# Attention phase: router transposes, logits staging and projection evacuation rescheduled at the end of each sequence's turn

A Trainium2 kernel in raw Bass, reviewed for correctness before it was run.

## The reference

~~~python
import numpy as np
import jax
import jax.numpy as jnp
def _softmax(x, axis=-1):
    return jax.nn.softmax(x, axis=axis)
def _gelu(x):
    return jax.nn.gelu(x, approximate=True)
def _silu(x):
    return jax.nn.silu(x)
def _sigmoid(x):
    return jax.nn.sigmoid(x)
def _layernorm(x, axis=-1, eps=1e-05):
    m = jnp.mean(x, axis=axis, keepdims=True)
    v = jnp.var(x, axis=axis, keepdims=True)
    return (x - m) / jnp.sqrt(v + eps)
def _scatter_add(tgt, idx, src, axis=0):
    return tgt.at[idx].add(src)
def _segment_sum(src, seg, n):
    return jax.ops.segment_sum(src, seg, n)
kernel_name = 'mk_sandwich_d1_jaxref_r4_866f90'
def setup_inputs(seed: int=0):
    np.random.seed(seed)
    _w = jnp.asarray
    def _L0_attn_setup():
        import jax, jax.numpy as jnp
        import numpy as np
        H = 16
        D_MODEL = 512
        HEAD_DIM = D_MODEL // H
        B, S = (4, 512)
        key = jax.random.key(seed)
        ks = jax.random.split(key, 9)
        std = D_MODEL ** (-0.5)
        hidden_states = jax.random.normal(ks[0], (B, S, D_MODEL), dtype=jnp.float32)
        q_w = jax.random.normal(ks[1], (H * HEAD_DIM, D_MODEL), dtype=jnp.float32) * std
        k_w = jax.random.normal(ks[2], (HEAD_DIM, D_MODEL), dtype=jnp.float32) * std
        v_w = jax.random.normal(ks[3], (HEAD_DIM, D_MODEL), dtype=jnp.float32) * std
        o_w = jax.random.normal(ks[4], (D_MODEL, H * HEAD_DIM), dtype=jnp.float32) * std
        q_b = jnp.zeros((H * HEAD_DIM,), dtype=jnp.float32)
        k_b = jnp.zeros((HEAD_DIM,), dtype=jnp.float32)
        v_b = jnp.zeros((HEAD_DIM,), dtype=jnp.float32)
        o_b = jnp.zeros((D_MODEL,), dtype=jnp.float32)
        return {'hidden_states': hidden_states, 'q_w': q_w, 'q_b': q_b, 'k_w': k_w, 'k_b': k_b, 'v_w': v_w, 'v_b': v_b, 'o_w': o_w, 'o_b': o_b}
    _L0_attn_in = _L0_attn_setup()
    def _L0_ffn_setup():
        import jax, jax.numpy as jnp
        import numpy as np
        E = 8
        TOP_K = 2
        H = 512
        I_MOE = 352
        I_SH = 1408
        B, S = (2, 512)
        def _moe_forward(hidden_states, router_weight, gate_up_proj, down_proj, sh_gate_w, sh_up_w, sh_down_w, shared_gate_w):
            b, s, h = hidden_states.shape
            x = hidden_states.reshape(-1, h)
            shared = jnp.einsum('ti,hi->th', jax.nn.silu(x @ sh_gate_w.T) * (x @ sh_up_w.T), sh_down_w)
            logits = x @ router_weight.T
            probs = jax.nn.softmax(logits.astype(jnp.float32), axis=-1)
            top_v, top_i = jax.lax.top_k(probs, TOP_K)
            top_v = top_v / top_v.sum(axis=-1, keepdims=True)
            combine = (jax.nn.one_hot(top_i, E, dtype=top_v.dtype) * top_v[..., None]).sum(axis=1)
            out = jnp.zeros_like(x)
            for e in range(E):
                gu = x @ gate_up_proj[e].T
                gate, up = (gu[:, :I_MOE], gu[:, I_MOE:])
                cur = jax.nn.silu(gate) * up @ down_proj[e].T
                out = out + cur * combine[:, e:e + 1]
            out = out + jax.nn.sigmoid(x @ shared_gate_w.T) * shared
            return out.reshape(b, s, h)
        key = jax.random.key(seed)
        ks = jax.random.split(key, 8)
        scale = 0.02
        return {'hidden_states': jax.random.normal(ks[0], (B, S, H), dtype=jnp.float32), 'router_weight': jax.random.normal(ks[1], (E, H), dtype=jnp.float32) * scale, 'gate_up_proj': jax.random.normal(ks[2], (E, 2 * I_MOE, H), dtype=jnp.float32) * scale, 'down_proj': jax.random.normal(ks[3], (E, H, I_MOE), dtype=jnp.float32) * scale, 'sh_gate_w': jax.random.normal(ks[4], (I_SH, H), dtype=jnp.float32) * scale, 'sh_up_w': jax.random.normal(ks[5], (I_SH, H), dtype=jnp.float32) * scale, 'sh_down_w': jax.random.normal(ks[6], (H, I_SH), dtype=jnp.float32) * scale, 'shared_gate_w': jax.random.normal(ks[7], (1, H), dtype=jnp.float32) * scale}
    _L0_ffn_in = _L0_ffn_setup()
    _d = {'L0_attn_hidden_states': _L0_attn_in['hidden_states'], 'L0_attn_q_w': _L0_attn_in['q_w'], 'L0_attn_q_b': _L0_attn_in['q_b'], 'L0_attn_k_w': _L0_attn_in['k_w'], 'L0_attn_k_b': _L0_attn_in['k_b'], 'L0_attn_v_w': _L0_attn_in['v_w'], 'L0_attn_v_b': _L0_attn_in['v_b'], 'L0_attn_o_w': _L0_attn_in['o_w'], 'L0_attn_o_b': _L0_attn_in['o_b'], 'L0_ffn_router_weight': _L0_ffn_in['router_weight'], 'L0_ffn_gate_up_proj': _L0_ffn_in['gate_up_proj'], 'L0_ffn_down_proj': _L0_ffn_in['down_proj'], 'L0_ffn_sh_gate_w': _L0_ffn_in['sh_gate_w'], 'L0_ffn_sh_up_w': _L0_ffn_in['sh_up_w'], 'L0_ffn_sh_down_w': _L0_ffn_in['sh_down_w'], 'L0_ffn_shared_gate_w': _L0_ffn_in['shared_gate_w']}
    _x0 = _d['L0_attn_hidden_states']
    _d['L0_attn_hidden_states'] = jax.random.normal(jax.random.fold_in(jax.random.key(seed), 1), (8, 512, 512), dtype=_x0.dtype)
    del _x0
    return _d
def reference(L0_attn_hidden_states, L0_attn_q_w, L0_attn_q_b, L0_attn_k_w, L0_attn_k_b, L0_attn_v_w, L0_attn_v_b, L0_attn_o_w, L0_attn_o_b, L0_ffn_router_weight, L0_ffn_gate_up_proj, L0_ffn_down_proj, L0_ffn_sh_gate_w, L0_ffn_sh_up_w, L0_ffn_sh_down_w, L0_ffn_shared_gate_w):
    def _L0_attn_ref(hidden_states, q_w, q_b, k_w, k_b, v_w, v_b, o_w, o_b):
        import jax, jax.numpy as jnp
        import numpy as np
        H = 16
        D_MODEL = 512
        HEAD_DIM = D_MODEL // H
        B, S = (4, 512)
        b, s, _ = hidden_states.shape
        q = (hidden_states @ q_w.T + q_b).reshape(b, s, H, HEAD_DIM)
        k = hidden_states @ k_w.T + k_b
        v = hidden_states @ v_w.T + v_b
        scores = jnp.einsum('bqhd,bkd->bhqk', q, k) / HEAD_DIM ** 0.5
        causal = jnp.triu(jnp.ones((s, s), dtype=bool), k=1)
        scores = jnp.where(causal[None, None], -jnp.inf, scores)
        attn = jax.nn.softmax(scores.astype(jnp.float32), axis=-1).astype(q.dtype)
        out = jnp.einsum('bhqk,bkd->bqhd', attn, v).reshape(b, s, H * HEAD_DIM)
        return out @ o_w.T + o_b
    def _L0_ffn_ref(hidden_states, router_weight, gate_up_proj, down_proj, sh_gate_w, sh_up_w, sh_down_w, shared_gate_w):
        import jax, jax.numpy as jnp
        import numpy as np
        E = 8
        TOP_K = 2
        H = 512
        I_MOE = 352
        I_SH = 1408
        B, S = (2, 512)
        def _moe_forward(hidden_states, router_weight, gate_up_proj, down_proj, sh_gate_w, sh_up_w, sh_down_w, shared_gate_w):
            b, s, h = hidden_states.shape
            x = hidden_states.reshape(-1, h)
            shared = jnp.einsum('ti,hi->th', jax.nn.silu(x @ sh_gate_w.T) * (x @ sh_up_w.T), sh_down_w)
            logits = x @ router_weight.T
            probs = jax.nn.softmax(logits.astype(jnp.float32), axis=-1)
            top_v, top_i = jax.lax.top_k(probs, TOP_K)
            top_v = top_v / top_v.sum(axis=-1, keepdims=True)
            combine = (jax.nn.one_hot(top_i, E, dtype=top_v.dtype) * top_v[..., None]).sum(axis=1)
            out = jnp.zeros_like(x)
            for e in range(E):
                gu = x @ gate_up_proj[e].T
                gate, up = (gu[:, :I_MOE], gu[:, I_MOE:])
                cur = jax.nn.silu(gate) * up @ down_proj[e].T
                out = out + cur * combine[:, e:e + 1]
            out = out + jax.nn.sigmoid(x @ shared_gate_w.T) * shared
            return out.reshape(b, s, h)
        return _moe_forward(hidden_states, router_weight, gate_up_proj, down_proj, sh_gate_w, sh_up_w, sh_down_w, shared_gate_w)
    x = L0_attn_hidden_states
    x = x + _layernorm(_L0_attn_ref(_layernorm(x, axis=-1), L0_attn_q_w, L0_attn_q_b, L0_attn_k_w, L0_attn_k_b, L0_attn_v_w, L0_attn_v_b, L0_attn_o_w, L0_attn_o_b), axis=-1)
    x = x + _layernorm(_L0_ffn_ref(_layernorm(x, axis=-1), L0_ffn_router_weight, L0_ffn_gate_up_proj, L0_ffn_down_proj, L0_ffn_sh_gate_w, L0_ffn_sh_up_w, L0_ffn_sh_down_w, L0_ffn_shared_gate_w), axis=-1)
    return x
_drawn_inputs = setup_inputs
def setup_inputs(seed=0):
    import zlib
    import numpy as np
    out = dict(_drawn_inputs(seed))
    spreads = {'L0_attn_q_b': (0.0, 0.1),
     'L0_attn_k_b': (0.0, 0.1),
     'L0_attn_v_b': (0.0, 0.1),
     'L0_attn_o_b': (0.0, 0.1)}
    factors = {}
    for name, (base, spread) in spreads.items():
        noise = np.random.default_rng([zlib.crc32(name.encode()), seed]).standard_normal(out[name].shape)
        drawn = base * np.exp(spread * noise) if base else spread * noise
        out[name] = jnp.asarray(drawn.astype(out[name].dtype))
    for name, factor in factors.items():
        out[name] = (out[name] * factor).astype(out[name].dtype)
    return out
~~~

## The kernel before

This version passed the check below.

Parts that the change does not touch are left out, as marked.

~~~python
import concourse.bass as bass
from concourse import mybir
from contextlib import ExitStack
F32 = mybir.dt.float32
F32R = mybir.dt.float32r
BF16 = mybir.dt.bfloat16
I32 = mybir.dt.int32
U32 = mybir.dt.uint32
ALU = mybir.AluOpType
ACT = mybir.ActivationFunctionType
AX_X = mybir.AxisListType.X
P = 128
S = 512
NB = 8
D = 512
C = D // P
QT = S // P
H = 16
HD = D // H
HG = P // HD
E = 8
R = E + 1
EPS = 1e-5
SCALE = float(HD) ** -0.5
MASKED = -3.0e38
I_MOE = 352
I_SH = 1408
TS = 512
NTT = NB * QT
NT = (2 * NB * S + E * (TS - 1)) // TS
SC = NT * TS // P
PASSES = ((0, 0), (0, 1), (1, 0))
MAGIC = float(0x5F3759DF - (1 << 22))
NEWTON = 3
# ... lines 35 to 41 left out
class InverseStd:
    STEPS = 4 * NEWTON + 1
# ... lines 44 to 96 left out
def build_attention(nc, x, wq, wvk, wo, wr, qb, vkb, ob, x1_out, xn_out, logits, idf, idb, mask, norm_constants):
    ctx = ExitStack()
    with ctx:
        def sb(name, shape, dt=F32):
            return ctx.enter_context(nc.sbuf_tensor("at_" + name, shape, dt))
        def sem(name):
            return ctx.enter_context(nc.semaphore("at_" + name))
# ... lines 104 to 120 left out
        Qs = sb("Qs", [3 * HD, H, S], F32R)
        Ks = sb("Ks", [3 * HD, S], F32R)
        V = sb("V", [P, QT, HD])
        ones_f = sb("ones_f", [P, QT, HD])
        PW = QT * (QT + 1) // 2 * P
        minus_max = [sb(f"minus_max{r}", [P, QT, P], F32R) for r in range(3)]
        PT = [sb(f"PT{r}", [P, HG, PW]) for r in range(2)]
        OT = [sb(f"OT{j}", [P, C, S], F32R) for j in range(2)]
        nmax = sb("nmax", [P, 3, QT])
        over_sum, mixed_f = sb("over_sum", [P, S]), sb("mixed_f", [P, S])
        ones = sb("ones", [P, P], F32R)
        norm = [InverseStd(nc, sb, sem, f"_{of}", norm_constants) for of in ("x", "projection", "x1")]
        lgT = y[0:R, 0, :]
        bank = [ctx.enter_context(nc.psum_tensor(f"at_bank{i}", [P, 512], F32)) for i in range(8)]
        S_ps, T_ps = bank[0:3], bank[4:7]
        sum_ps, A_ps = bank[3], bank[7]
        X_ps = bank[0:4]
        O_ps = [bank[4], bank[5], bank[6], bank[7]]
        w_in, w_split = sem("w_in"), sem("w_split")
        b_in = sem("b_in")
        x_in_s, x_res_s = sem("x_in_s"), sem("x_res_s")
        q_moved = [sem(f"q_moved{c}") for c in range(C)]
        q_spilled = [sem(f"q_spilled{c}") for c in range(C)]
        k_moved = sem("k_moved")
        q_dram = nc.dram_tensor("q_dram", (2, C, P, S), F32, kind="Internal").ap()
        x1_stored, xn_stored = sem("x1_stored"), sem("xn_stored")
        scores, shifted, summed, mixed, projected = (sem("scores"), sem("shifted"), sem("summed"), sem("mixed"),
                                                     sem("projected"))
        xT1_ps, qkv_ps, v_ps, xT2_ps = sem("xT1_ps"), sem("qkv_ps"), sem("v_ps"), sem("xT2_ps")
        rt_ps, lg_ps = sem("rt_ps"), sem("lg_ps")
        halved, inverted, mixed_taken = sem("halved"), sem("inverted"), sem("mixed_taken")
        max_ready, xT1_lo, xT2_lo, OT_lo = sem("max_ready"), sem("xT1_lo"), sem("xT2_lo"), sem("OT_lo")
        qkv_lo, v_ready, y_ready, lg_ready = sem("qkv_lo"), sem("v_ready"), sem("y_ready"), sem("lg_ready")
        pt_ready, xT1_hi, xT2_hi, OT_hi = sem("pt_ready"), sem("xT1_hi"), sem("xT2_hi"), sem("OT_hi")
        qkv_hi, x_normed, y_normed, xn_ready, lgT_ready = (sem("qkv_hi"), sem("x_normed"), sem("y_normed"),
                                                           sem("xn_ready"), sem("lgT_ready"))
        x1_ready, diagonal_ready, ones_ready = sem("x1_ready"), sem("diagonal_ready"), sem("ones_ready")
        S_UNITS = [((2, 0), (0, (QT - 1) * P)), ((3, 0),), ((1, 0),)]
        T_UNITS = [((0, 0),), ((3, 0), (1, P)), ((2, 0),)]
        TOFF = [0, (QT + 1) * P, 2 * QT * P, QT * P]
        TFROM = [0, QT * P, 2 * QT * P]
        TW = [QT * P, QT * P, 2 * P]
        UNIT_PS = [S_ps[0], S_ps[1], S_ps[2], S_ps[0], S_ps[1]]
        AV_STEP = [HG * g + HG + 2 for g in range(C)]
# ... lines 165 to 173 left out
        def _(sp):
# ... lines 175 to 182 left out
            def store_x1(n):
                sp.wait_ge(x1_ready, QT * n + QT)
                sp.dma_start(seq(x1_out, n), y[:]).then_inc(x1_stored, 16)
            def store_xn(n):
                sp.wait_ge(xn_ready, QT * n + QT)
                sp.dma_start(seq(xn_out, n), xn2[:]).then_inc(xn_stored, 16)
            def move_qkv(n):
# ... lines 190 to 206 left out
            sp.dma_start(x_res[:], seq(x, 0)).then_inc(x_res_s, 16)
            def turn(b, first, last):
                if not last:
                    sp.wait_ge(xT1_ps, C * b + C)
                    sp.dma_start(x_in[:], seq(x, b + 1)).then_inc(x_in_s, 16)
                if not first:
                    sp.wait_ge(x1_ready, QT * b)
                    sp.dma_start(x_res[:], seq(x, b)).then_inc(x_res_s, 16)
                    store_x1(b - 1)
                if not last:
                    sp.wait_ge(shifted, 3 * H * b + 3 * H)
                    move_qkv(b + 1)
                if not first:
                    store_xn(b - 1)
            turns(sp, turn)
            store_x1(NB - 1)
            store_xn(NB - 1)
            sp.wait_ge(x1_stored, 16 * NB)
            sp.wait_ge(xn_stored, 16 * NB)
        @block.tensor
        def _(pe):
            def split_product(out, w, x_, cols, xcols):
                n = 0
                for c in range(C):
                    for i, j in PASSES:
                        last = nc.tensor.matmul(out, w[i][:, c, cols], x_[j][:, c, xcols],
                                                start=(n == 0), stop=(n == 3 * C - 1))
                        n += 1
                return last
            def transpose_x(src, c, out, done):
                for t in range(QT):
                    last = nc.tensor.transpose(out[:, t * P:(t + 1) * P], src[:, t, c * P:(c + 1) * P], idf[:])
                last.then_inc(done, 1)
            def project_qkv(n, u, start=False):
# ... lines 241 to 246 left out
                if u == 0:
                    last = split_product(S_ps[0][0:2 * HD, :], wvk_s, xT, slice(0, 2 * HD), slice(0, S))
                else:
                    last = split_product(UNIT_PS[u][:], wq_s, xT, slice((u - 1) * P, u * P), slice(0, S))
                last.then_inc(qkv_ps, 1)
            def transpose_v(n):
                pe.wait_ge(pt_ready, 3 * H * n)
                pe.wait_ge(qkv_lo, 5 * n + 1)
                for j in range(QT):
                    last = nc.tensor.matmul(T_ps[0][:, j * HD:(j + 1) * HD], vk[0:HD, j * P:(j + 1) * P],
                                            idf[0:HD, 0:HD], start=True, stop=True)
                last.then_inc(v_ps, 1)
            pe.wait_ge(ones_ready, 2)
            pe.wait_ge(x_normed, QT)
            for c in range(C):
                transpose_x(x_in, c, X_ps[c], xT1_ps)
            for u in range(5):
                project_qkv(0, u, True)
            transpose_v(0)
            def transpose_xn(n, chunks):
                pe.wait_ge(xn_ready, QT * n + QT)
                for c in chunks:
                    transpose_x(xn2, c, X_ps[c], xT2_ps)
            def route(n):
                pe.wait_ge(xT2_lo, C * n + C)
                split_product(S_ps[0][0:R, :], wr_s, xT, slice(0, R), slice(0, S)).then_inc(rt_ps, 1)
                pe.wait_ge(lgT_ready, n + 1)
                for t in range(QT):
                    last = nc.tensor.matmul(S_ps[2][:, t * R:(t + 1) * R], lgT[:, t * P:(t + 1) * P],
                                            idf[0:R, 0:R], start=True, stop=True)
                last.then_inc(lg_ps, 1)
            def over_keys(weights, out, g):
                for j in range(QT):
                    for k in range(HG):
                        last = nc.tensor.matmul(out[HD * k:HD * k + HD, j * P:S], weights[:, j, :],
                                                PT[g % 2][:, k, TOFF[j]:TOFF[j] + (QT - j) * P],
                                                start=(j == 0), stop=(j == QT - 1), tile_position=(0, HD * k))
                return last
            def turn(b, first, last):
                for s in range(H + 3):
                    if s < H:
                        if s == 0:
                            pe.wait_ge(k_moved, 48 * b + 48)
                            pe.wait_ge(v_ready, b + 1)
                            if not first:
                                pe.wait_ge(lg_ready, b - 1)
                        if s % HG == 0:
                            pe.wait_ge(q_moved[s // HG], 48 * b + 48)
                        for u, tiles in enumerate(S_UNITS):
                            if s > 0:
                                pe.wait_ge(max_ready, 3 * H * b + 3 * (s - 1) + u + 1)
                            for i, col in tiles:
                                n = (i + 1) * P
                                nc.tensor.matmul(S_ps[u][:, col:col + n], Qs[:, s, i * P:(i + 1) * P], Ks[:, 0:n],
                                                 start=((i, col) == tiles[0]), stop=False)
                            i, col = tiles[0]
                            nc.tensor.matmul(S_ps[u][:, col + i * P:col + (i + len(tiles)) * P], idb[:, 0, :],
                                             mask[:, 0:len(tiles), :].rearrange("p t k -> p (t k)"),
                                             start=False, stop=True).then_inc(scores, 1)
                    if s == H and not last:
                        pe.wait_ge(x_normed, QT * b + 2 * QT)
                        pe.wait_ge(max_ready, 3 * H * b + 3 * H)
                        for c in range(C):
                            if c == C - 1:
                                pe.wait_ge(inverted, QT * (C * b + C - 1))
                            transpose_x(x_in, c, X_ps[c], xT1_ps)
                    if 2 <= s < H + 2:
                        h = s - 2
                        pe.wait_ge(diagonal_ready, H * b + h + 1)
                        for tb, tiles in enumerate(T_UNITS):
                            if h > 0:
                                pe.wait_ge(pt_ready, 3 * H * b + 3 * (h - 1) + tb + 1)
                            elif not first:
                                pe.wait_ge(y_ready, QT * b)
                            for j, col in tiles:
                                n = (QT - j) * P
                                nc.tensor.matmul(T_ps[tb][:, col:col + n], Ks[:, j * P:(j + 1) * P], Qs[:, h, j * P:S],
                                                 start=((j, col) == tiles[0]), stop=False)
                            nc.tensor.matmul(T_ps[tb][:, 0:len(tiles) * P], mask[:, 0, :],
                                             idb[:, 0:len(tiles), :].rearrange("p t k -> p (t k)"), start=False, stop=False)
                            for j, col in tiles:
                                n = (QT - j) * P
                                lastt = nc.tensor.matmul(T_ps[tb][:, col:col + n], ones[:],
                                                         minus_max[h % 3][:, j:QT, :].rearrange("p i k -> p (i k)"),
                                                         start=False, stop=((j, col) == tiles[-1]))
                            lastt.then_inc(shifted, 1)
                    if s == H and not last:
                        project_qkv(b + 1, 0)
                        project_qkv(b + 1, 1)
                    if s == H + 1 and not last:
                        for u in (2, 3, 4):
                            project_qkv(b + 1, u)
                    if s in AV_STEP:
                        g = AV_STEP.index(s)
                        pe.wait_ge(pt_ready, 3 * H * b + 3 * HG * (g + 1))
                        if g > 0:
                            pe.wait_ge(inverted, QT * (C * b + g))
                        over_keys(ones_f, sum_ps, g).then_inc(summed, 1)
                    if s - 1 in AV_STEP or s == H + 2:
                        g = C - 1 if s == H + 2 else AV_STEP.index(s - 1)
                        if g > 0:
                            pe.wait_ge(mixed_taken, C * b + g)
                        over_keys(V, A_ps, g).then_inc(mixed, 1)
                if not last:
                    transpose_v(b + 1)
                if not first:
                    if not last:
                        pe.wait_ge(qkv_lo, 5 * b + 10)
                    transpose_xn(b - 1, range(C - 1))
                for c in range(C):
                    pe.wait_ge(OT_lo, C * b + c + 1)
                    if c == 0 and not last:
                        pe.wait_ge(v_ready, b + 2)
                    for i in range(QT):
                        if c == 0 and i == QT - 1:
                            pe.wait_ge(mixed_taken, C * b + C)
                        for n, (j, k) in enumerate(PASSES):
                            lastt = nc.tensor.matmul(O_ps[i][:], OT[j][:, c, i * P:(i + 1) * P], wo_s[k][:, c, :],
                                                     start=(c == 0 and n == 0), stop=(c == C - 1 and n == 2))
                        if c == C - 1:
                            lastt.then_inc(projected, 1)
                if not first:
                    transpose_xn(b - 1, [C - 1])
                    route(b - 1)
            turns(pe, turn)
            pe.wait_ge(lg_ready, NB - 1)
            transpose_xn(NB - 1, range(C))
            route(NB - 1)
        @block.vector
        def _(dve):
            dve.wait_ge(b_in, 48)
            nc.vector.memset(vks_s[HD:2 * HD, :], SCALE)
            nc.vector.memset(vks_s[0:HD, :], 1.0).then_inc(w_split, 1)
            dve.wait_ge(w_split, 1)
            nc.vector.tensor_tensor(vkbs_s[:], vkb_s[:], vks_s[:], ALU.mult).then_inc(w_split, 1)
            def whole_norm(k, n, src, ready):
                for i in range(QT):
                    dve.wait_ge(ready, QT * n + i + 1)
                    norm[k].row_stats(src, i)
                norm[k].await_stats(n)
                norm[k].aggregate()
                norm[k].halve(n)
                norm[k].shift_bits(n)
                norm[k].guess(n)
            def low_x(n, c, ps, hi_sem, lo_sem):
                dve.wait_ge(hi_sem, C * n + c + 1)
                nc.vector.tensor_tensor(xT[1][:, c, :], ps[:], xT[0][:, c, :].bitcast(F32),
# ... lines 394 to 420 left out
                last = nc.vector.tensor_copy(dst[0][:], src)
            last.then_inc(halved, 1)
            dve.wait_ge(halved, 1)
            for src, dst in ((y[:], wq_s), (xn2[:], wo_s), (x_res[:, :, 0:2 * HD], wvk_s),
                             (x_res[:, :, 2 * HD:2 * HD + R], wr_s)):
                last = nc.vector.tensor_tensor(dst[1][:], src, dst[0][:].bitcast(F32), ALU.subtract)
            last.then_inc(w_split, 2)
            for c in range(C):
                low_x(0, c, X_ps[c], xT1_hi, xT1_lo)
            for u in range(5):
                low_qkv(0, u)
            take_v(0)
            def take_projection(n):
                dve.wait_ge(x1_stored, 16 * n)
                dve.wait_ge(xn_ready, QT * n)
                dve.wait_ge(projected, QT * n + QT)
                for i in range(QT):
                    last = nc.vector.tensor_tensor(y[:, i, :], O_ps[i][:], ob_s[:], ALU.add)
                    last.then_inc(y_ready, 1)
            def take_logits(n):
                dve.wait_ge(lg_ps, n + 1)
                nc.vector.tensor_copy(logits[:, bass.ds(QT * n, QT), :],
                                      S_ps[2][:, 0:QT * R].rearrange("p (t r) -> p t r", t=QT)).then_inc(lg_ready, 1)
            def invert_sums(n, g, i):
                dve.wait_ge(summed, C * n + g + 1)
                nc.vector.reciprocal(over_sum[:, i * P:(i + 1) * P], sum_ps[:, i * P:(i + 1) * P]).then_inc(inverted, 1)
            def scale_mixed(n, g):
                dve.wait_ge(mixed, C * n + g + 1)
                dve.wait_ge(inverted, QT * (C * n + g + 1))
                nc.vector.tensor_tensor(mixed_f[:], A_ps[:], over_sum[:], ALU.mult).then_inc(mixed_taken, 1)
            def low_mixed(n, g):
                dve.wait_ge(OT_hi, C * n + g + 1)
                nc.vector.tensor_tensor(OT[1][:, g, :], mixed_f[:], OT[0][:, g, :].bitcast(F32),
                                        ALU.subtract).then_inc(OT_lo, 1)
            def turn(b, first, last):
                if not first:
                    take_projection(b - 1)
                norms = []
                if not first:
                    norms += [(1, b - 1, y, y_ready, 0), (2, b - 1, y, x1_ready, 10)]
                if not last:
                    norms.append((0, b + 1, x_in, x_in_s, 4))
                for s in range(H):
                    ending = [(k, n) for k, n, _, _, at in norms if s == at + QT]
                    for u, tiles in enumerate(S_UNITS):
                        if u == 0:
                            for k, n in ending:
                                norm[k].await_stats(n)
                            if s >= 3:
                                dve.wait_ge(diagonal_ready, H * b + s - 2)
                            elif not first:
                                dve.wait_ge(diagonal_ready, H * b)
                        dve.wait_ge(scores, 3 * H * b + 3 * s + u + 1)
                        for i, col in tiles:
                            last_ = nc.vector.tensor_reduce(nmax[:, s % 3, i:i + 1], S_ps[u][:, col:col + (i + 1) * P],
                                                            AX_X, ALU.max, negate=True)
                        last_.then_inc(max_ready, 1)
# ... lines 478 to 495 left out
                if not last:
                    for c in range(C):
                        low_x(b + 1, c, X_ps[c], xT1_hi, xT1_lo)
                low_mixed(b, C - 2)
                if not last:
                    for u in range(5):
                        low_qkv(b + 1, u)
                for i in range(QT):
                    invert_sums(b, C - 1, i)
                scale_mixed(b, C - 1)
                if not last:
                    take_v(b + 1)
                low_mixed(b, C - 1)
                if not first:
                    for c in range(C - 1):
                        low_x(b - 1, c, X_ps[c], xT2_hi, xT2_lo)
                if not first:
                    low_x(b - 1, C - 1, X_ps[C - 1], xT2_hi, xT2_lo)
                    take_logits(b - 1)
            turns(dve, turn)
            take_projection(NB - 1)
            whole_norm(1, NB - 1, y, y_ready)
            whole_norm(2, NB - 1, y, x1_ready)
            for c in range(C):
                low_x(NB - 1, c, X_ps[c], xT2_hi, xT2_lo)
            take_logits(NB - 1)
        @block.scalar
        def _(act):
            def normalize(dst, src, k, n, i, done):
                act.wait_ge(norm[k].ready, n + 1)
                nc.scalar.activation(dst[:, i, :], src[:, i, :], ACT.Identity, bias=norm[k].bias[:, i:i + 1],
                                     scale=norm[k].rstd[:, i:i + 1]).then_inc(done, 1)
            def high_x(n, c, ps, ps_sem, hi_sem):
                act.wait_ge(ps_sem, C * n + c + 1)
                nc.scalar.activation(xT[0][:, c, :], ps[:], ACT.Copy).then_inc(hi_sem, 1)
            def high_qkv(n, u, start=False):
                act.wait_ge(qkv_ps, 5 * n + u + 1)
                if u == 0:
                    if start:
                        act.wait_ge(w_split, 2)
                    else:
                        act.wait_ge(k_moved, 48 * n)
                    nc.scalar.activation(vk[:], S_ps[0][0:2 * HD, :], ACT.Identity, bias=vkbs_s[:],
                                         scale=vks_s[:]).then_inc(qkv_hi, 1)
                else:
                    if u > 2:
                        act.wait_ge(q_spilled[u - 3], 32 * n + 32)
                    elif not start:
                        act.wait_ge(q_spilled[u + 1], 32 * n)
                    nc.scalar.activation(q_h[(u - 1) % 2][0][:], UNIT_PS[u][:], ACT.Identity,
                                         bias=qb_s[:, u - 1:u]).then_inc(qkv_hi, 1)
            for i in range(QT):
                normalize(x_in, x_in, 0, 0, i, x_normed)
            for c in range(C):
                high_x(0, c, X_ps[c], xT1_ps, xT1_hi)
            for u in range(5):
                high_qkv(0, u, True)
            def high_mixed(n, g, start=False):
                act.wait_ge(mixed_taken, C * n + g + 1)
                if g == 0 and not start:
                    act.wait_ge(projected, QT * n)
                nc.scalar.activation(OT[0][:, g, :], mixed_f[:], ACT.Copy).then_inc(OT_hi, 1)
            def take_lgT(n):
                act.wait_ge(rt_ps, n + 1)
                act.wait_ge(x1_stored, 16 * n + 16)
                nc.scalar.activation(lgT, S_ps[0][0:R, :], ACT.Copy).then_inc(lgT_ready, 1)
            def turn(b, first, last):
                def exp(h, tb):
                    act.wait_ge(shifted, 3 * H * b + 3 * h + tb + 1)
                    g = h // HG
                    if h % HG == 0 and tb == 0:
                        if g >= 2:
                            act.wait_ge(mixed, C * b + g - 1)
                        elif not first:
                            act.wait_ge(mixed, C * b)
                    nc.scalar.activation(PT[g % 2][:, h % HG, TFROM[tb]:TFROM[tb] + TW[tb]],
                                         T_ps[tb][:, 0:TW[tb]], ACT.Exp).then_inc(pt_ready, 1)
                for s in range(2, H + 2):
                    if s - 3 in AV_STEP[:C - 2]:
                        high_mixed(b, AV_STEP.index(s - 3), first)
                    if s == H and not last:
                        for c in range(C):
                            high_x(b + 1, c, X_ps[c], xT1_ps, xT1_hi)
                    if s == H:
                        high_mixed(b, C - 2)
                    for tb in range(3):
                        exp(s - 2, tb)
                    for i in (0, 1) if s % 2 == 0 else (2, 3):
                        if s in (8, 9) and not first:
                            normalize(y, y, 1, b - 1, i, y_normed)
                        if s in (12, 13) and not last:
                            normalize(x_in, x_in, 0, b + 1, i, x_normed)
                    if s == H and not last:
                        high_qkv(b + 1, 0)
                        high_qkv(b + 1, 1)
                if not last:
                    for u in (2, 3, 4):
                        high_qkv(b + 1, u)
                if not first:
                    act.wait_ge(xn_stored, 16 * b - 16)
                    for i in range(QT):
                        normalize(xn2, y, 2, b - 1, i, xn_ready)
                high_mixed(b, C - 1)
                if not first:
                    for c in range(C):
                        high_x(b - 1, c, X_ps[c], xT2_ps, xT2_hi)
                    take_lgT(b - 1)
            turns(act, turn)
# ... lines 604 to 606 left out
            for i in range(QT):
                normalize(xn2, y, 2, NB - 1, i, xn_ready)
            for c in range(C):
                high_x(NB - 1, c, X_ps[c], xT2_ps, xT2_hi)
            take_lgT(NB - 1)
        @block.gpsimd
        def _(pool):
# ... lines 614 to 619 left out
            nc.gpsimd.tensor_copy(ones[:], ones_f[:].rearrange("p t d -> p (t d)")).then_inc(ones_ready, 1)
            def turn(b, first, last):
                for h in range(H):
                    pool.wait_ge(max_ready, 3 * H * b + 3 * h + 3)
                    if h >= 3:
                        pool.wait_ge(shifted, 3 * H * b + 3 * (h - 2))
                    elif not first:
                        pool.wait_ge(shifted, 3 * H * b)
                    nc.gpsimd.tensor_tensor(minus_max[h % 3][:], idf[:].unsqueeze(1).to_broadcast([P, QT, P]),
                                            nmax[:, h % 3, :].unsqueeze(2).to_broadcast([P, QT, P]),
                                            ALU.mult).then_inc(diagonal_ready, 1)
                    if h == 5 and not first:
                        norm[1].refine(b - 1)
                    if h == 8 and not last:
                        norm[0].refine(b + 1)
                    if 8 <= h < 8 + QT and not first:
                        add_residual(b - 1, h - 8)
                if not first:
                    norm[2].refine(b - 1)
            norm[0].refine(0)
# ... lines 640 to 644 left out
def build_routing(nc, logits, gate, weight, slot, token_of_slot, tile_expert, idx_hi=None):
    ctx = ExitStack()
    with ctx:
        def sb(name, shape, dt=F32):
            return ctx.enter_context(nc.sbuf_tensor("ro_" + name, shape, dt))
        def sem(name):
            return ctx.enter_context(nc.semaphore("ro_" + name))
# ... lines 652 to 677 left out
        rank_ps = ctx.enter_context(nc.psum_tensor("ro_rank_ps", [P, NTT * E], F32))
        total_ps = ctx.enter_context(nc.psum_tensor("ro_total_ps", [P, NTT * E], F32))
        inverse_ps = ctx.enter_context(nc.psum_tensor("ro_inverse_ps", [P, 512], F32))
# ... lines 681 to 702 left out
        def _(act):
            act.wait_ge(shifted, 1)
            nc.scalar.activation(prob[:], t1[:], ACT.Exp)
            nc.scalar.activation(gate[:], logits[:, :, E], ACT.Exp, scale=-1.0).then_inc(exponentials, 1)
        @block.tensor
        def _(pe):
            pe.wait_ge(constants, 2)
            pe.wait_ge(picks_ready, 1)
            nc.tensor.matmul(rank_ps[:], before[:], picked[:].rearrange("p t e -> p (t e)"), start=True, stop=True)
            nc.tensor.matmul(total_ps[:], ones[:], picked[:].rearrange("p t e -> p (t e)"),
                             start=True, stop=True).then_inc(counted, 1)
            for n in range(2 * NTT):
                pe.wait_ge(hot, n + 1)
                last = nc.tensor.matmul(inverse_ps[:, 0:SC], lane_hot[n % 4][:], column_hot[n % 4][:],
                                        start=(n == 0), stop=(n == 2 * NTT - 1))
                last.then_inc(used, 1)
# ... lines 719 to 796 left out
class GatedProducts:
# ... lines 798 to 801 left out
    def gate_up(self, n, c, gate_cols, up_cols):
# ... lines 803 to 805 left out
        for which, cols in enumerate((gate_cols, up_cols)):
            step = 0
            for k in range(C):
                for i, j in PASSES:
                    last = self.nc.tensor.matmul(self.gate_up_ps[c % 2][which][0:m, :], cols(i, k), self.xT[j][:, k, :],
                                                 start=(step == 0), stop=(step == 3 * C - 1))
                    step += 1
        last.then_inc(self.s["gate_up_done"], 1)
    def down(self, n, c, weights):
# ... lines 815 to 818 left out
        for i in range(QT):
            for step, (j, k) in enumerate(PASSES):
                last = self.nc.tensor.matmul(self.out_ps[i][:], self.act[c % 2][j][0:m, i * P:(i + 1) * P], weights(k),
                                             start=(c == 0 and step == 0), stop=(c == self.NC - 1 and step == 2))
            if c == self.NC - 1:
                last.then_inc(self.s["out_done"], 1)
        if c < self.NC - 1:
            last.then_inc(self.s["down_done"], 1)
    def transpose_x(self, src, c, idf):
        ps = self.gate_up_ps[1 - c // 2][c % 2]
        for t in range(QT):
            last = self.nc.tensor.transpose(ps[:, t * P:(t + 1) * P], src[:, t, c * P:(c + 1) * P], idf[:])
        last.then_inc(self.s["xT_done"], 1)
def high_x(nc, n, c, xT, gate_up_ps, s):
    nc.scalar.wait_ge(s["xT_done"], C * n + c + 1)
    nc.scalar.activation(xT[0][:, c, :], gate_up_ps[1 - c // 2][c % 2][:], ACT.Copy).then_inc(s["xT_hi"], 1)
def low_x(nc, n, c, xT, gate_up_ps, s):
    nc.vector.wait_ge(s["xT_hi"], C * n + c + 1)
    nc.vector.tensor_tensor(xT[1][:, c, :], gate_up_ps[1 - c // 2][c % 2][:], xT[0][:, c, :].bitcast(F32),
# ... lines 838 to 857 left out
GATED_SEMS = ("xT_done", "xT_hi", "xT_lo", "gate_up_done", "silu_ready", "product", "act_ready", "down_done",
              "out_done", "out_taken")
def build_experts(nc, xn, gu, dn, ys, token_of_slot, tile_expert, idf):
    ctx = ExitStack()
    with ctx:
        def sb(name, shape, dt=F32):
            return ctx.enter_context(nc.sbuf_tensor("ex_" + name, shape, dt))
        def sem(name):
            return ctx.enter_context(nc.semaphore("ex_" + name))
        rows = [P] * (I_MOE // P) + [I_MOE % P]
        NC = len(rows)
# ... lines 869 to 878 left out
        bank = [ctx.enter_context(nc.psum_tensor(f"ex_bank{i}", [P, 512], F32)) for i in range(8)]
# ... lines 880 to 884 left out
        PIECES = [(0, k) for k in range(C)] + [(1, c) for c in range(NC)]
        TURN = [PIECES[0:3], PIECES[3:5], PIECES[5:7]]
        WN = len(PIECES)
# ... lines 888 to 917 left out
        def _(pool):
# ... lines 919 to 934 left out
            gather(NT - 1, 0, NT // 2 + 1)
        @block.tensor
        def _(pe):
            g = GatedProducts(nc, pe, rows, xT, act_s, gate_up_ps, out_ps, s)
# ... lines 939 to 941 left out
            def turn(n, r, last):
# ... lines 943 to 948 left out
                for c in range(NC):
                    g.gate_up(n, c, gate(c), up(c))
                    if c == NC - 1 and not last:
                        pe.wait_ge(gathered[1 - r], 16 * QT * ((n - r) // 2 + 1 + r) if isinstance(n, int)
                                   else 8 * QT * (n - r) + 16 * QT * (1 + r))
# ... lines 954 to 1000 left out
        def _(dve):
            for q in range(WN):
                split_lo(0, 0, q)
            for c in range(C):
                low_x(nc, 0, c, xT, gate_up_ps, s)
            def turn(n, r, last):
                q = 0
# ... lines 1008 to 1013 left out
                if not last:
                    for c in range(C):
                        low_x(nc, n + 1, c, xT, gate_up_ps, s)
            turns(dve, turn)
def build_shared(nc, xn, shg, shu, shd, ys, x1, out, gate, weight, slot, idf, norm_constants):
    ctx = ExitStack()
    with ctx:
        def sb(name, shape, dt=F32):
            return ctx.enter_context(nc.sbuf_tensor("sh_" + name, shape, dt))
        def sem(name):
            return ctx.enter_context(nc.semaphore("sh_" + name))
        NC = I_SH // P
# ... lines 1026 to 1038 left out
        bank = [ctx.enter_context(nc.psum_tensor(f"sh_bank{i}", [P, 512], F32)) for i in range(8)]
# ... lines 1040 to 1055 left out
        def _(sp):
# ... lines 1057 to 1075 left out
            sp.wait_ge(stored, 16 * NB)
        @block.tensor
        def _(pe):
            g = GatedProducts(nc, pe, rows, xT, act_s, gate_up_ps, out_ps, s)
# ... lines 1080 to 1082 left out
            def turn(b, last):
                pe.wait_ge(s["xT_lo"], C * b + C)
                for c in range(NC):
                    pe.wait_ge(w_lo, c + 1)
                    g.gate_up(b, c, lambda j, k: gate_s[j][:, k, c * P:(c + 1) * P],
                              lambda j, k: up_s[j][:, k, c * P:(c + 1) * P])
                    if c == NC - 1 and not last:
                        pe.wait_ge(x_in_s, 16 * b + 32)
                        pe.wait_ge(s["act_ready"], NC * b + NC - 1)
# ... lines 1092 to 1106 left out
        def _(act):
# ... lines 1108 to 1123 left out
            def turn(b, last, begun=0):
                for c in range(begun, NC):
                    gate_silu(nc, b, c, rows, silu, gate_up_ps, s)
                    if c == 3 and begun == 0:
                        normalize(b - 1)
                if not last:
# ... lines 1130 to 1204 left out
def build_constants(nc, idf, idb, mask, norm_constants):
    with nc.semaphore("made") as made, nc.sbuf_tensor("mask_f", [P, P], F32) as mask_f, nc.Block() as block:
# ... lines 1207 to 1223 left out
def build_layer(nc, x, wq, wvk, wo, wr, qb, vkb, ob, gu, dn, shg, shu, shd, out):
    def scratch(name, rows):
        return nc.dram_tensor(name, (rows, D), F32, kind="Internal").ap()
# ... lines 1227 to 1229 left out
    with ExitStack() as ctx:
        def sb(name, shape, dt=F32):
            return ctx.enter_context(nc.sbuf_tensor(name, shape, dt))
# ... lines 1233 to 1247 left out
def kernel(**inputs):
# ... lines 1249 to 1270 left out
    args = [nc.dram_tensor(k, v.shape, F32, kind="ExternalInput").ap() for k, v in arrays.items()]
    out = nc.dram_tensor("out", (NB * S, D), F32, kind="ExternalOutput").ap()
# ... lines 1273 to 1276 left out
~~~

## The change

The change tightens the tail of each attention turn. All four chunks of the previous sequence's normalised rows are transposed before the output projection, its router product is slipped in ahead of the last projection chunk, and the projection is evacuated tile by tile at the end of the same turn instead of at the start of the next. The router logits are staged in `over_sum` rather than `y`, and their transposes go to `sum_ps`, so the score banks are free at once for the next sequence. The guard on the logits bank therefore moves from the first score step to the first use of `sum_ps`.

~~~diff
--- before.py
+++ after.py
@@ -129,9 +129,9 @@
         nmax = sb("nmax", [P, 3, QT])
         over_sum, mixed_f = sb("over_sum", [P, S]), sb("mixed_f", [P, S])
         ones = sb("ones", [P, P], F32R)
         norm = [InverseStd(nc, sb, sem, f"_{of}", norm_constants) for of in ("x", "projection", "x1")]
-        lgT = y[0:R, 0, :]
+        lgT = over_sum[0:R, :]
         bank = [ctx.enter_context(nc.psum_tensor(f"at_bank{i}", [P, 512], F32)) for i in range(8)]
         S_ps, T_ps = bank[0:3], bank[4:7]
         sum_ps, A_ps = bank[3], bank[7]
         X_ps = bank[0:4]
@@ -262,18 +262,19 @@
                 transpose_x(x_in, c, X_ps[c], xT1_ps)
             for u in range(5):
                 project_qkv(0, u, True)
             transpose_v(0)
-            def transpose_xn(n, chunks):
+            def transpose_xn(n):
                 pe.wait_ge(xn_ready, QT * n + QT)
-                for c in chunks:
+                for c in range(C):
                     transpose_x(xn2, c, X_ps[c], xT2_ps)
             def route(n):
                 pe.wait_ge(xT2_lo, C * n + C)
                 split_product(S_ps[0][0:R, :], wr_s, xT, slice(0, R), slice(0, S)).then_inc(rt_ps, 1)
+            def transpose_logits(n):
                 pe.wait_ge(lgT_ready, n + 1)
                 for t in range(QT):
-                    last = nc.tensor.matmul(S_ps[2][:, t * R:(t + 1) * R], lgT[:, t * P:(t + 1) * P],
+                    last = nc.tensor.matmul(sum_ps[:, t * R:(t + 1) * R], lgT[:, t * P:(t + 1) * P],
                                             idf[0:R, 0:R], start=True, stop=True)
                 last.then_inc(lg_ps, 1)
             def over_keys(weights, out, g):
                 for j in range(QT):
@@ -287,10 +288,8 @@
                     if s < H:
                         if s == 0:
                             pe.wait_ge(k_moved, 48 * b + 48)
                             pe.wait_ge(v_ready, b + 1)
-                            if not first:
-                                pe.wait_ge(lg_ready, b - 1)
                         if s % HG == 0:
                             pe.wait_ge(q_moved[s // HG], 48 * b + 48)
                         for u, tiles in enumerate(S_UNITS):
                             if s > 0:
@@ -340,8 +339,10 @@
                         g = AV_STEP.index(s)
                         pe.wait_ge(pt_ready, 3 * H * b + 3 * HG * (g + 1))
                         if g > 0:
                             pe.wait_ge(inverted, QT * (C * b + g))
+                        elif not first:
+                            pe.wait_ge(lg_ready, b)
                         over_keys(ones_f, sum_ps, g).then_inc(summed, 1)
                     if s - 1 in AV_STEP or s == H + 2:
                         g = C - 1 if s == H + 2 else AV_STEP.index(s - 1)
                         if g > 0:
@@ -351,10 +352,13 @@
                     transpose_v(b + 1)
                 if not first:
                     if not last:
                         pe.wait_ge(qkv_lo, 5 * b + 10)
-                    transpose_xn(b - 1, range(C - 1))
+                    pe.wait_ge(inverted, QT * (C * b + C))
+                    transpose_xn(b - 1)
                 for c in range(C):
+                    if c == C - 1 and not first:
+                        route(b - 1)
                     pe.wait_ge(OT_lo, C * b + c + 1)
                     if c == 0 and not last:
                         pe.wait_ge(v_ready, b + 2)
                     for i in range(QT):
@@ -365,14 +369,14 @@
                                                      start=(c == 0 and n == 0), stop=(c == C - 1 and n == 2))
                         if c == C - 1:
                             lastt.then_inc(projected, 1)
                 if not first:
-                    transpose_xn(b - 1, [C - 1])
-                    route(b - 1)
+                    transpose_logits(b - 1)
             turns(pe, turn)
             pe.wait_ge(lg_ready, NB - 1)
-            transpose_xn(NB - 1, range(C))
+            transpose_xn(NB - 1)
             route(NB - 1)
+            transpose_logits(NB - 1)
         @block.vector
         def _(dve):
             dve.wait_ge(b_in, 48)
             nc.vector.memset(vks_s[HD:2 * HD, :], SCALE)
@@ -429,19 +433,20 @@
                 low_x(0, c, X_ps[c], xT1_hi, xT1_lo)
             for u in range(5):
                 low_qkv(0, u)
             take_v(0)
-            def take_projection(n):
-                dve.wait_ge(x1_stored, 16 * n)
-                dve.wait_ge(xn_ready, QT * n)
-                dve.wait_ge(projected, QT * n + QT)
+            def take_projection(n, first):
+                if not first:
+                    dve.wait_ge(x1_stored, 16 * n)
+                    dve.wait_ge(xn_ready, QT * n)
                 for i in range(QT):
+                    dve.wait_ge(projected, QT * n + i + 1)
                     last = nc.vector.tensor_tensor(y[:, i, :], O_ps[i][:], ob_s[:], ALU.add)
                     last.then_inc(y_ready, 1)
             def take_logits(n):
                 dve.wait_ge(lg_ps, n + 1)
                 nc.vector.tensor_copy(logits[:, bass.ds(QT * n, QT), :],
-                                      S_ps[2][:, 0:QT * R].rearrange("p (t r) -> p t r", t=QT)).then_inc(lg_ready, 1)
+                                      sum_ps[:, 0:QT * R].rearrange("p (t r) -> p t r", t=QT)).then_inc(lg_ready, 1)
             def invert_sums(n, g, i):
                 dve.wait_ge(summed, C * n + g + 1)
                 nc.vector.reciprocal(over_sum[:, i * P:(i + 1) * P], sum_ps[:, i * P:(i + 1) * P]).then_inc(inverted, 1)
             def scale_mixed(n, g):
@@ -452,10 +457,8 @@
                 dve.wait_ge(OT_hi, C * n + g + 1)
                 nc.vector.tensor_tensor(OT[1][:, g, :], mixed_f[:], OT[0][:, g, :].bitcast(F32),
                                         ALU.subtract).then_inc(OT_lo, 1)
             def turn(b, first, last):
-                if not first:
-                    take_projection(b - 1)
                 norms = []
                 if not first:
                     norms += [(1, b - 1, y, y_ready, 0), (2, b - 1, y, x1_ready, 10)]
                 if not last:
@@ -506,15 +509,14 @@
                 if not last:
                     take_v(b + 1)
                 low_mixed(b, C - 1)
                 if not first:
-                    for c in range(C - 1):
+                    for c in range(C):
                         low_x(b - 1, c, X_ps[c], xT2_hi, xT2_lo)
+                take_projection(b, first)
                 if not first:
-                    low_x(b - 1, C - 1, X_ps[C - 1], xT2_hi, xT2_lo)
                     take_logits(b - 1)
             turns(dve, turn)
-            take_projection(NB - 1)
             whole_norm(1, NB - 1, y, y_ready)
             whole_norm(2, NB - 1, y, x1_ready)
             for c in range(C):
                 low_x(NB - 1, c, X_ps[c], xT2_hi, xT2_lo)
@@ -556,9 +558,8 @@
                     act.wait_ge(projected, QT * n)
                 nc.scalar.activation(OT[0][:, g, :], mixed_f[:], ACT.Copy).then_inc(OT_hi, 1)
             def take_lgT(n):
                 act.wait_ge(rt_ps, n + 1)
-                act.wait_ge(x1_stored, 16 * n + 16)
                 nc.scalar.activation(lgT, S_ps[0][0:R, :], ACT.Copy).then_inc(lgT_ready, 1)
             def turn(b, first, last):
                 def exp(h, tb):
                     act.wait_ge(shifted, 3 * H * b + 3 * h + tb + 1)
~~~

## The check

The check is the build for the chip, then a run in the instruction-level simulator with its race detector on. The run must end, and the outputs must be finite and agree with the reference within bounds. The ways it can end:

A. it passes
B. a data race: two accesses to the same memory (SBUF, PSUM or DRAM) that nothing orders, a PSUM bank conflict among them
C. a semaphore race: a wait that different increments can meet, or an increment or clear that is not ordered with a wait and can change what the wait sees
D. deadlock or hang: instructions wait on each other for ever, whether the build finds the cycle, the simulator stops, or the run times out
E. NaN or inf turns up in an output or on the way
F. wrong values: finite, but they differ from the reference by more than the check allows
G. a read of memory that was never written or still holds another tile's data, or an access out of bounds
H. the build refuses the kernel: no space, an operand or instruction that the hardware rules do not allow, or a check of the builder such as low-precision accumulation
I. the chip stops the program with an error

## The review, before the run

**Staging buffer `lgT = over_sum[0:R, :]`.** ACT writes it in `take_lgT(b - 1)`.
- The last reader before that is DVE's `scale_mixed(b, C - 1)`. ACT has already waited `mixed_taken, C * n + g + 1` in `high_mixed(b, C - 1)`, which precedes it in ACT's stream.
- PE reads `lgT` in `transpose_logits`, after `lgT_ready`.
- The next DVE write is `invert_sums(b + 1, 0, i)`. It waits on `summed`, which PE raises only after those transposes. Dropping the `x1_stored` wait is right, because `y` is no longer involved.

**Bank 3 (`sum_ps`, `X_ps[3]`).**
- `transpose_xn` now writes all four chunks early. The new wait `inverted, QT * (C * b + C)` covers the last reciprocal's read.
- `low_x` reads the bank. `route` waits `xT2_lo, C * n + C` before the later `transpose_logits` overwrites it.
- `take_logits` then reads it, and the next turn's `over_keys(ones_f, sum_ps, 0)` must wait for that read.

**Banks 0 to 2.** `route` writes `S_ps[0]` after all four `xT2_lo`. ACT's read of it is closed by `lgT_ready`, which PE waits on before the next turn. Logits no longer use `S_ps[2]`, so removing the guard at `s == 0` is sound.

**Banks 4 to 7 and `y`.**
- `take_projection` waits `projected, QT * n + i + 1` per tile, and each tile has its own bank. PE may still be writing the next bank, which does not collide.
- PE's reuse of these banks waits `y_ready, QT * b`.
- Overwriting `y` waits for `x1_stored, 16 * n` and `xn_ready, QT * n`. Skipping both on the first turn is safe, since both would be waits for zero.

**End-of-turn order.** DVE runs `low_mixed(b, C - 1)`, four `low_x`, `take_projection(b)`, then `take_logits(b - 1)`. PE runs the transposes, three projection chunks, `route`, the last chunk, then the logits transposes. ACT runs `high_mixed`, four `high_x`, then `take_lgT`. These interlock without a cycle.

**Counts of `lg_ready`, the place that deserves the least trust.** Its only increment is in `take_logits(n)`. DVE calls that as `take_logits(b - 1)` at the end of turn b, only when `not first`.
- Turn 0 gives no increment, the end of turn 1 gives 1, and the end of turn 2 gives 2.
- On entry to turn b ≥ 1 the semaphore therefore holds b − 1. The old guard `pe.wait_ge(lg_ready, b - 1)` matched this. So does `pe.wait_ge(lg_ready, NB - 1)` after all turns.

The new guard is `elif not first: pe.wait_ge(lg_ready, b)`, reached in turn b at `s = AV_STEP[0] = HG + 2 = 6`.
- In turn 1 PE waits for 1 while the semaphore is 0.
- The increment to 1 is `take_logits(0)` at DVE's end of turn 1. It needs `lg_ps >= 1`, from `transpose_logits(0)` at PE's end of turn 1, behind this very wait.
- PE has issued the scores for step 6 and issues none for step 7. DVE stops at `scores, 3 * H * b + 3 * s + u + 1` with s = 7. ACT and Pool drain what they have and stop behind them.
- No other instruction raises `lg_ready`, so the cycle cannot break. The hazard itself needs only b − 1, the logits of sequence b − 2 read out at the end of the previous turn.

**What could fail earlier.** Turn 0 runs no routing, and its only new work is `take_projection(0, True)`, ordered as above. The shapes `over_sum[0:R, :]` and `sum_ps[:, 0:QT * R]` fit their tensors, and every operand is still fp32. No race, unwritten read or build rule comes up before the stall. Numerics are unchanged.

Chances: A 2%, B 2%, C 1%, D 93%, E 0.5%, F 0.5%, G 0.3%, H 0.5%, I 0.2%.

Forecast: D

## The result

The version deadlocked.

~~~text
DeadlockException: Deadlock detected!
simulate(): machine quiescent with 43 timeline(s) still parked — deadlock:
  core 0 I-1244: parked on DeviceAcquire { device: Engine { engine: PE, component: WAIT_STAGE }, role: OTHER, parts: DeviceParts { mask: 65535, mode: 0 } }
  core 0 I-1244: parked on SemWait { wait: SyncWait { sync_type: semaphore, id: 153, ant_name: Some("at_lg_ready"), wait_mode: sem_ge_reg, wait_value: None, wait_reg: Some("PE_PE_turns_fori_1035_i_snap_1038") }, receive_overhead_ns: 29 }
  core 0 I-1245: parked on DeviceAcquire { device: Engine { engine: PE, component: WAIT_STAGE }, role: OTHER, parts: DeviceParts { mask: 65535, mode: 0 } }
  core 0 I-1246: parked on DeviceAcquire { device: Engine { engine: PE, component: WAIT_STAGE }, role: OTHER, parts: DeviceParts { mask: 65535, mode: 0 } }
  core 0 I-1247: parked on DeviceAcquire { device: Engine { engine: PE, component: WAIT_STAGE }, role: OTHER, parts: DeviceParts { mask: 65535, mode: 0 } }
  core 0 I-1248: parked on DeviceAcquire { device: Engine { engine: PE, component: WAIT_STAGE }, role: OTHER, parts: DeviceParts { mask: 65535, mode: 0 } }
  core 0 I-1249: parked on DeviceAcquire { device: Engine { engine: PE, component: WAIT_STAGE }, role: OTHER, parts: DeviceParts { mask: 65535, mode: 0 } }
  core 0 I-1250: parked on DeviceAcquire { device: Engine { engine: PE, component: WAIT_STAGE }, role: OTHER, parts: DeviceParts { mask: 65535, mode: 0 } }
  core 0 I-1251: parked on DeviceAcquire { device: Engine { engine: PE, component: WAIT_STAGE }, role: OTHER, parts: DeviceParts { mask: 65535, mode: 0 } }
  core 0 I-1252: parked on DeviceAcquire { device: Engine { engine: PE, component: ISSUE_QUEUE }, role: OTHER, parts: DeviceParts { mask: 65535, mode: 0 } }
  core 0 I-3057: parked on SemWait { wait: SyncWait { sync_type: semaphore, id: 132, ant_name: Some("at_scores"), wait_mode: sem_ge_reg, wait_value: None, wait_reg: Some("DVE_tmp_3054") }, receive_overhead_ns: 7 }
  core 0 I-3058: parked on DeviceAcquire { device: Engine { engine: DVE, component: WAIT_STAGE }, role: OTHER, parts: DeviceParts { mask: 65535, mode: 0 } }
  core 0 I-3909: parked on SemWait { wait: SyncWait { sync_type: semaphore, id: 133, ant_name: Some("at_shifted"), wait_mode: sem_ge_reg, wait_value: None, wait_reg: Some("Activation_tmp_3906") }, receive_overhead_ns: 8 }
  core 0 I-3911: parked on DeviceAcquire { device: Engine { engine: Activation, component: WAIT_STAGE }, role: OTHER, parts: DeviceParts { mask: 65535, mode: 0 } }
[cut]
~~~

## The repair

A later version passed the same check. Against the failing version:

~~~diff
--- before.py
+++ after.py
@@ -366,26 +366,26 @@
                             pe.wait_ge(mixed_taken, C * b + C)
                         for n, (j, k) in enumerate(PASSES):
                             lastt = nc.tensor.matmul(O_ps[i][:], OT[j][:, c, i * P:(i + 1) * P], wo_s[k][:, c, :],
                                                      start=(c == 0 and n == 0), stop=(c == C - 1 and n == 2))
                         if c == C - 1:
                             lastt.then_inc(projected, 1)
                 if not first:
                     transpose_logits(b - 1)
             turns(pe, turn)
-            pe.wait_ge(lg_ready, NB - 1)
+            pe.wait_ge(lg_ready, NB)
             transpose_xn(NB - 1)
             route(NB - 1)
             transpose_logits(NB - 1)
         @block.vector
         def _(dve):
             dve.wait_ge(b_in, 48)
-            nc.vector.memset(vks_s[HD:2 * HD, :], SCALE)
+            nc.vector.memset(vks_s[HD:2 * HD, :], SCALE).then_inc(lg_ready, 1)
             nc.vector.memset(vks_s[0:HD, :], 1.0).then_inc(w_split, 1)
             dve.wait_ge(w_split, 1)
             nc.vector.tensor_tensor(vkbs_s[:], vkb_s[:], vks_s[:], ALU.mult).then_inc(w_split, 1)
             def whole_norm(k, n, src, ready):
                 for i in range(QT):
                     dve.wait_ge(ready, QT * n + i + 1)
                     norm[k].row_stats(src, i)
                 norm[k].await_stats(n)
                 norm[k].aggregate()
~~~

## Which parts matter

Each of these was run through the same check:

- only the part of the repair at lines 375 to 375 (from `pe.wait_ge(lg_ready, NB - 1)`) of the failing version: deadlocked, as before
- only the part of the repair at lines 382 to 382 (from `nc.vector.memset(vks_s[HD:2 * HD, :], SCALE)`) of the failing version: passed the check

## Why

**The fault.** The failing version guards the first use of `sum_ps` in a turn with `elif not first:` and `pe.wait_ge(lg_ready, b)`. In the code shown, only `take_logits` raises `lg_ready`. DVE calls it as `take_logits(b - 1)` at the end of turn b, when not first. The first turn therefore adds nothing, and k later turns add k. Before the end of turn b the count can be at most b − 1, so the wait asks for one more than can exist.

**Code order.** In PE's turn, the guard sits in the step loop at `s in AV_STEP` with g = 0. HG is 4, so this is s = 6. `transpose_logits(b - 1)`, which raises `lg_ps`, is the last thing in the same turn. On DVE, the sixteen score steps come first and `take_logits(b - 1)` comes last, behind `dve.wait_ge(lg_ps, n + 1)`.

**The cycle.** In turn 1 PE waits for `lg_ready` at 1 while it is 0. The increment needs `lg_ps`, which PE raises only after the wait. PE thus waits for its own later instruction, through DVE.

**The other engines**, counted for turn 1:
- PE has issued scores for steps 0 to 6, so `scores` reaches 48 + 21 = 69. DVE's step 7 needs 70.
- PE has issued the shifted scores for heads 0 to 4, so `shifted` reaches 48 + 15 = 63. ACT's head 5 needs 64.

The message agrees. I-1244 on PE is parked on `at_lg_ready`, a DVE instruction on `at_scores`, and an Activation instruction on `at_shifted`. PE's wait register is named `PE_PE_turns_fori_1035_i_snap_1038`, which looks like the loop index itself and so matches `b` with nothing subtracted.

The old guard asked for `b - 1` at `s == 0`. When it moved, the target went up by one while the increments stayed where they were.

**The repair.** The line that removes the fault is `nc.vector.memset(vks_s[HD:2 * HD, :], SCALE).then_inc(lg_ready, 1)`. It gives the semaphore a head start of 1, so after the logits of sequence b − 2 are read it holds 1 + (b − 1) = b. Alone it passed.

It cures the fault. With the head start, b still demands b − 1 calls of `take_logits`, which is exactly the read of `sum_ps` that must precede turn b's sums. Turn 1, with no earlier logits, passes at once.

The other line, `pe.wait_ge(lg_ready, NB)`, does not touch the fault. Alone it deadlocked as before, since it stands after all the turns and is never reached. It keeps the tail wait in step with the head start. With the memset alone, `NB - 1` is met one `take_logits` early.

That the check still passed fits another order. `transpose_xn(NB - 1)` also waits `xn_ready`, and those normalised rows depend on `whole_norm` calls that DVE issues after its last loop `take_logits`.

A one-line alternative is to restore `b - 1` in the moved guard; not run.

**Not settled.** The register values are not printed and the listing is cut. The turn and step numbers come from counting. The body of `turns` is not shown.

## On a chip

The code gives the chip the same unsatisfiable wait, so the kernel would hang there until the execute timed out; not run on a chip. This rests on the code and on the Trainium skill's page "Debugging Trainium Hangs", which names unsatisfiable semaphore waits among the usual causes of kernel hangs.

## The review in hindsight

The review was right, in letter and in cause. The deciding step was to tabulate `lg_ready` by turn: "Turn 0 gives no increment, the end of turn 1 gives 1", against a wait that asks for 1 in the middle of turn 1. It then followed the increment back to `transpose_logits(0)` "behind this very wait", and predicted that DVE would stop at the scores of step 7. The tool shows DVE parked on `at_scores`.

It also stated what the guard truly needs, "only b − 1, the logits of sequence b − 2". The repair supplies the same condition by adding one to the count instead of taking one from the wait.

There are two loose statements. "On entry to turn b ≥ 1 the semaphore therefore holds b − 1" is the value once DVE has finished the previous turn. PE may enter earlier. The phrase "every operand is still fp32" is too broad, since several operands such as `Qs` and `OT` are `F32R`; it holds for the buffers that changed role. Neither affects the forecast.

## What to carry to other kernels

When a guard moves to another place in a pipelined loop, recount its semaphore for the first trip that reaches it: the increments possible by then against the value asked for. If the producer runs one trip behind and is skipped on the first trip, the target must carry that lag, or the semaphore needs a head start. When a head start of one is added, recount every other wait on that semaphore too: a target that was right before now quietly demands one event fewer. A passing check does not show that such a wait still guards what it was written for.
